# A change to a kernel

A Trainium2 kernel in raw Bass. Each change is traced through the code before it is run; then its result is given, and at the end why.

## The inputs

From the reference program:

~~~python
kernel_name = 'mk_gnn_preln_d4_gnn_r16_1c521f'
~~~

The reference program's inputs, by name, type and shape:

~~~text
x: float32 [3125, 256]
src: int32 [103125]
dst: int32 [103125]
edge_attr_18: float32 [103125, 18]
edge_attr_64: float32 [103125, 64]
edge_type_8: int32 [103125]
edge_weight: float32 [103125]
L0_gnn_Wqkv: float32 [256, 512]
L0_gnn_bqkv: float32 [512]
L0_gnn_Wk_rpe: float32 [18, 128]
L0_gnn_bk_rpe: float32 [128]
L0_gnn_Wq_rpe: float32 [18, 128]
L0_gnn_bq_rpe: float32 [128]
L1_gnn_Wq: float32 [256, 256]
L1_gnn_bq: float32 [256]
L1_gnn_Wk: float32 [256, 256]
L1_gnn_bk: float32 [256]
L1_gnn_Wv: float32 [256, 256]
L1_gnn_bv: float32 [256]
L1_gnn_We: float32 [64, 32]
L1_gnn_be: float32 [32]
L1_gnn_Wo: float32 [256, 256]
L1_gnn_bo: float32 [256]
L1_gnn_ln1_g: float32 [256]
L1_gnn_ln1_b: float32 [256]
L1_gnn_ln2_g: float32 [256]
L1_gnn_ln2_b: float32 [256]
L1_gnn_W1: float32 [256, 1024]
L1_gnn_b1: float32 [1024]
L1_gnn_W2: float32 [1024, 256]
L1_gnn_b2: float32 [256]
L1_gnn_alpha: float32 [1]
L1_gnn_beta: float32 [1]
L2_gnn_weight: float32 [8, 256, 256]
L2_gnn_gamma: float32 [256]
L2_gnn_beta: float32 [256]
L3_gnn_W: float32 [256, 256]
L3_gnn_attn_l: float32 [4, 64]
L3_gnn_attn_r: float32 [4, 64]
L3_gnn_bias: float32 [256]
~~~

## The kernel

This version passes the check below. Parts that the changes do not touch are left out, as marked.

~~~python
from contextlib import ExitStack, contextmanager
import concourse.bass as bass
from concourse import mybir
F32 = mybir.dt.float32
BF16 = mybir.dt.bfloat16
I32 = mybir.dt.int32
ALU = mybir.AluOpType
ACT = mybir.ActivationFunctionType
AX_X = mybir.AxisListType.X
P = 128
N, DIM, E = 3125, 256, 103125
BN = P - 2
NB = -(-N // BN)
NR = NB * BN
LAST = N - (NB - 1) * BN
G = 8
DUOS = G // 2
TI = 808
ISTEPS = TI // G
DUO = 2 * P
T = 856
# ... lines 22 to 27 left out
TB = -(-T // P)
# ... lines 29 to 34 left out
LN_EPS = 1e-5
class Order:
    def __init__(self, label, attrs, width, **words):
        self.label, self.attrs, self.width, self.words = label, attrs, width, words
# ... lines 39 to 43 left out
        self.out_width = DIM + 2 * heads
@contextmanager
def phase(nc, label):
    sems = []
    with ExitStack() as ctx:
        class Ph:
            @staticmethod
            def sbuf(name, shape, dt=F32):
                return ctx.enter_context(nc.sbuf_tensor(f"{label}_{name}", shape, dt))
            @staticmethod
            def sem(name):
                s = nc.alloc_semaphore(f"{label}_{name}")
                sems.append(s)
                return s
            @staticmethod
            def block():
                return nc.Block()
# ... lines 61 to 76 left out
                def link(ins):
                    n[0] += 1
                    ins.then_inc(pool_step, 1)
                    pool.wait_ge(pool_step, n[0])
# ... lines 81 to 111 left out
def sort_all(nc, C, A, x, by_src, by_dst, projected, kv0, q0):
    ps = C.psum
    ROUND = 4
# ... lines 115 to 118 left out
    H = projected.shape[1]
    FA = A["edge_attr_64"].shape[1]
# ... lines 121 to 139 left out
    with phase(nc, "sort") as ph:
        src_i, dst_i, type_i = (ph.sbuf(name, [P, TI], I32) for name in ("src_i", "dst_i", "type_i"))
        weight = ph.sbuf("weight", [P, TI])
# ... lines 143 to 163 left out
        behind = ph.sbuf("behind", [NB, T // 2])
# ... lines 165 to 170 left out
        earlier = ph.sbuf("earlier", [P, 2, P], BF16)
# ... lines 172 to 181 left out
        feat = ph.sbuf("feat", [P, ROUND, G, FA])
# ... lines 183 to 185 left out
        stats = ph.sbuf("stats", [P, 6])
        moments = ph.sbuf("moments", [P, 2])
        root = ph.sbuf("root", [P, 3])
        shift = ph.sbuf("shift", [P, 1])
# ... lines 190 to 200 left out
        weights_in = ph.sem("weights_in")
        dve_step = ph.sem("dve_step")
        made = [0]
        def link(dve, ins):
            made[0] += 1
            ins.then_inc(dve_step, 1)
            dve.wait_ge(dve_step, made[0])
        with ph.block() as block:
            @block.gpsimd
            def _(pool):
                for (tile, _), pad in zip(loads, (N, N, 0, 0.0)):
                    pool.memset(tile[:], pad).then_inc(filled, 1)
                pool.memset(duo_w[:], 0.0).then_inc(filled, 1)
                pool.memset(keys_of[0].rec[:], 0.0).then_inc(filled, 1)
                pool.memset(keys_of[1].rec[:], 0.0).then_inc(filled, 1)
                pool.iota(duo_i[:], pattern=[[DUO, T // 2]], base=0, channel_multiplier=0).then_inc(filled, 1)
                for K in keys_of:
                    pool.memset(K.seg_prev[:], 0.0).then_inc(filled, 1)
                    pool.memset(K.seg_head[:], 0.0).then_inc(filled, 1)
            @block.scalar
            def _(act):
                for order in C.orders:
                    act.dma_start(order.rec[0:EP].rearrange("(s p c) w -> p s (c w)", p=P, c=G),
                                  order.blank[:].rearrange("p c w -> p (c w)").unsqueeze(1).to_broadcast([P, STEPS, G * order.width])
                                  ).then_inc(order.blanked, 16)
# ... lines 226 to 263 left out
        sums = ph.sem("sums")
# ... lines 265 to 471 left out
                    def turn(j, b, h):
                        act.wait_ge(turned, at(j, b)(2, h + 1))
                        act.copy(hot_hi_t[:, b % 2, 4 * h:4 * h + 4, :], ps[0:NB, 0, :].rearrange("k (c e) -> k c e", c=4)
                                 ).then_inc(turned_copied, 1)
# ... lines 476 to 536 left out
                    def turn(j, b, h):
                        pe.wait_ge(hot_ready, at(j, b)(2, 2))
                        if not opening(j, b, 1) or h:
                            pe.wait_ge(turned_copied, at(j, b)(2, h))
                        for c in range(4):
                            last = pe.matmul(ps[0:NB, 0, P * c:P * c + P], hot_hi[:, b % 2, 4 * h + c, :], C.ident_b[:],
                                             start=True, stop=True)
                        last.then_inc(turned, 1)
# ... lines 545 to 628 left out
            def _(dve):
                lay_out(dve, by_dst, ps[0:NB, SPARE, 0:P], 1)
                dve.wait_ge(weights_in, 64)
                dve.wait_ge(x_in, 32)
                dve.tensor_scalar(qkv_b[:, 0:QW], qkv_b[:, 0:QW], QSCALE, None, ALU.mult)
            @block.tensor
            def _(pe):
                lay_out_sums(pe, 1)
        moments_ready = ph.sem("moments_ready")
        moments_begun = ph.sem("moments_begun")
        root_done = ph.sem("root_done")
        shift_ready = ph.sem("shift_ready")
# ... lines 641 to 734 left out
        with ph.block() as block:
            @block.sync
            def _(sp):
                with nc.allow_non_contiguous_dma(reason="one word per tile"):
                    for i, K in enumerate(keys_of):
                        O = K.order
# ... lines 741 to 759 left out
            def _(pe):
                for i, K in enumerate(keys_of):
                    pe.wait_ge(cont_step, 2 * i + 2)
                    for k in range(TB):
                        last = pe.matmul(ps[:, 2 * i + k // 4, P * (k % 4):P * (k % 4) + P],
                                         K.order.cont_key[:, k:k + 1].to_broadcast([P, P]), C.ident[:], start=True, stop=True)
                    last.then_inc(cont_rows, 1)
class Consts:
    pass
def make_constants(nc, ctx):
    def sb(name, shape, dt=F32):
        return ctx.enter_context(nc.sbuf_tensor(name, shape, dt))
    C = Consts()
    C.psum = ctx.enter_context(nc.psum_tensor("banks", [P, 8, 512], F32))
    C.ident, C.ident_b = sb("ident", [P, P]), sb("ident_b", [P, P], BF16)
    C.lower, C.upper = sb("lower", [P, P]), sb("upper", [P, P])
    C.ones, C.to_next = sb("ones", [P, P]), sb("to_next", [P, P])
    C.zeros_b = sb("zeros_b", [P, P], BF16)
    C.iota, C.iota_i, C.iota_b = sb("iota", [P, P]), sb("iota_i", [P, P], I32), sb("iota_b", [P, P], BF16)
    C.columns, C.minus_p = sb("columns", [P, 2, P]), sb("minus_p", [P, 1])
    return C
def make_order(nc, ctx, label, attrs, width, **words):
    def sb(name, shape, dt=F32):
        return ctx.enter_context(nc.sbuf_tensor(f"{label}_{name}", shape, dt))
    O = Order(label, attrs, width, **words)
    O.rec = nc.dram_tensor(f"{label}_records", (EP, width), F32, kind="Internal").ap()
# ... lines 786 to 789 left out
    O.blanked = nc.alloc_semaphore(f"{label}_blanked")
# ... lines 791 to 794 left out
def edge_layer(nc, C, L, label, tab, q, acc, weights):
    kind, H, O, koff = L.kind, L.heads, L.order, L.koff
    MW, OW, ps = L.msg_width, L.out_width, C.psum
# ... lines 798 to 808 left out
    UNROLL = 12
# ... lines 810 to 840 left out
    with phase(nc, label) as ph:
# ... lines 842 to 870 left out
        weights_in = ph.sem("weights_in")
# ... lines 872 to 894 left out
        summed = ph.sem("summed")
        sums_copied = ph.sem("sums_copied")
        ends_out = ph.sem("ends_out")
        added = ph.sem("added")
# ... lines 899 to 903 left out
        with ph.block() as block:
# ... lines 905 to 1183 left out
            def _(dve):
# ... lines 1185 to 1297 left out
                def body(j, b):
                    inside = b < size(j)
                    older, oldest, gone = (lagging(j, b, lag) for lag in (1, 2, 3))
                    here = (j, b) if inside else None
# ... lines 1302 to 1304 left out
                    blocks = blocks_of(dve, O, *gone, UNROLL) if gone else None
# ... lines 1306 to 1336 left out
def relation_sums(nc, C, O, label, tab, acc):
# ... lines 1338 to 1340 left out
    ps = C.psum
    BUFS = BUFS2
# ... lines 1343 to 1352 left out
    with phase(nc, label) as ph:
        rec = ph.sbuf("rec", [P, BUFS, G, RW])
        reci = rec[:].bitcast(I32)
        rows = ph.sbuf("rows", [P, BUFS, G, DIM])
# ... lines 1357 to 1362 left out
        summed = ph.sem("summed")
        added = ph.sem("added")
        with ph.block() as block:
            @block.sync
            def _(sp):
                records = O.rec.rearrange("(t p) w -> p t w", p=P)
                def body(j, b, ahead):
                    sp.wait_ge(summed, (j * BUFS + b) * PAIRS - (BUFS - 1) * PAIRS) if not (isinstance(j, int) and j == 0) else None
                    sp.dma_start(rec[:, b], records[:, bass.ds(j * (BUFS * G) + b * G, G), word0:O.width]).then_inc(rec_in[b], 16)
                steps(sp, body)
            @block.gpsimd
            def _(pool):
                def body(j, b, ahead):
                    pool.wait_ge(rec_in[b], j * 16 + 16)
                    pool.sem_inc(gathers_begun, 1)
                    for c in range(G):
                        pool.indirect_dma_start(rows[:, b, c, :], None, tab,
                                                bass.IndirectOffsetOnAxis(ap=reci[:, b, c, idx:idx + 1], axis=0)
                                                ).then_inc(gathered[b][c // 4], 16)
                steps(pool, body)
            @block.tensor
            def _(pe):
                def body(j, b, ahead):
                    n = at(j, b)
                    pe.wait_ge(hot_ready, n(1, 1))
                    for m in range(PAIRS):
                        if m % 2 == 0:
                            pe.wait_ge(gathered[b][m // 2], j * 64 + 64)
                        if not (isinstance(j, int) and j == 0 and b == 0):
                            pe.wait_ge(added, n(PAIRS, m) - (PAIRS - 1))
# ... lines 1393 to 1395 left out
                        last.then_inc(summed, 1)
                steps(pe, body)
            @block.vector
            def _(dve):
                dve.tensor_copy(ps[:, 7, 0:P], C.iota[:]).then_inc(cleared, 1)
                dve.wait_ge(cleared, 1)
                def one_hot(j, b):
                    if not (isinstance(j, int) and j == 0):
                        dve.wait_ge(summed, at(j, b)(PAIRS, 0) - (BUFS - 1) * PAIRS)
# ... lines 1405 to 1408 left out
                dve.memset(acc[:], 0.0).then_inc(cleared, 1)
                dve.wait_ge(cleared, 2)
                def body(j, b, ahead):
# ... lines 1412 to 1414 left out
                    blocks = blocks_of(dve, O, j, b, BUFS)
                    for m in range(PAIRS):
                        dve.wait_ge(summed, n(PAIRS, m + 1))
                        if not (isinstance(j, int) and j == 0 and b == 0 and m == 0):
                            dve.wait_ge(added, n(PAIRS, m))
# ... lines 1420 to 1426 stand in the diff
    dh = DIM // H
    GROUP = 5
    GROUPS = NB // GROUP
    with phase(nc, label) as ph:
        conts = ph.sbuf("conts", [P, TB, CW])
        left = ph.sbuf("left", [P, TB, CW])
        parts = ph.sbuf("parts", [P, 3, TB, CW], BF16)
        pick = ph.sbuf("pick", [P, GROUP, TB, P], BF16)
        node_id = ph.sbuf("node_id", [P, GROUP, P])
# ... lines 1436 to 1439 left out
        factor = ph.sbuf("factor", [P, TB, H])
        below = ph.sbuf("below", [P, TB, H])
        count = ph.sbuf("count", [P, 3, GROUP])
        shift = ph.sbuf("shift", [P, 2, GROUP, H])
        most = ph.sbuf("most", [P, GROUP, H])
# ... lines 1445 to 1451 stand in the diff
        conts_scaled = ph.sem("conts_scaled")
        exp_done = ph.sem("exp_done")
        dve_step = ph.sem("dve_step")
        back_in = ph.sem("back_in")
        pick_ready = ph.sem("pick_ready")
        ids_moved = ph.sem("ids_moved")
        conts_summed = ph.sem("conts_summed")
        def picks(dve, j):
            first = isinstance(j, int) and j == 0
            for b in range(GROUP):
                if not first:
                    dve.wait_ge(conts_summed, j * GROUP + (b + 1 - GROUP))
                    if b == 0:
                        dve.wait_ge(ids_moved, j)
                dve.tensor_tensor(pick[:, b], node_id[:, b, :].unsqueeze(1).to_broadcast([P, TB, P]),
                                  bc(O.cont_key[:], P), ALU.is_equal).then_inc(pick_ready, 1)
            dve.wait_ge(pick_ready, j * GROUP + GROUP)
            dve.tensor_scalar(node_id[:], node_id[:], float(GROUP * BN), None, ALU.add).then_inc(ids_moved, 1)
        with ph.block() as block:
# ... lines 1471 to 1482 stand in the diff
            @block.tensor
            def _(pe):
                pe.wait_ge(conts_in, 32)
                for k in range(TB):
                    last = pe.transpose(ps[0:H, k // 4, P * (k % 4):P * (k % 4) + P], conts[:, k, MW:MW + H], C.ident[:])
                last.then_inc(max_turned, 1)
                pe.wait_ge(row_ready, 1)
                for k in range(TB):
                    last = pe.transpose(ps[:, 2, H * k:H * k + H], max_row[:, P * k:P * k + P], C.ident[0:H, 0:H])
                last.then_inc(max_turned, 1)
            @block.scalar
            def _(act):
                act.wait_ge(conts_scaled, 1)
                act.activation(factor[:], below[:], ACT.Exp).then_inc(exp_done, 1)
            @block.vector
            def _(dve):
                made = [0]
                def link(ins):
                    made[0] += 1
                    ins.then_inc(dve_step, 1)
                    dve.wait_ge(dve_step, made[0])
# ... lines 1504 to 1516 left out
                turned = ps[:, 2, 0:TB * H].rearrange("p (k h) -> p k h", k=TB)
                dve.tensor_tensor(below[:], conts[:, :, MW:MW + H], turned, ALU.subtract).then_inc(conts_scaled, 1)
# ... lines 1519 to 1526 left out
                link(dve.tensor_tensor(left[:], conts[:], parts[:, 0], ALU.subtract))
                link(dve.tensor_copy(parts[:, 1], left[:]))
                link(dve.tensor_tensor(conts[:], left[:], parts[:, 1], ALU.subtract))
                link(dve.tensor_copy(parts[:, 2], conts[:]))
        more_copied = ph.sem("more_copied")
        copies_begun = ph.sem("copies_begun")
        shift_ready = ph.sem("shift_ready")
        scale_ready = ph.sem("scale_ready")
# ... lines 1535 to 1540 stand in the diff
                    first = isinstance(j, int) and j == 0
                    for b in range(GROUP):
                        pe.wait_ge(pick_ready, j * GROUP + b + 1)
                        if not first:
                            pe.wait_ge(more_copied, j * GROUP + (b + 1 - GROUP))
                        for k in range(TB):
# ... lines 1547 to 1551 left out
            def _(act):
                for j in repeated(act, GROUPS):
                    for b in range(GROUP):
                        act.wait_ge(conts_summed, j * GROUP + b + 1)
                        act.sem_inc(copies_begun, 1)
                        act.copy(more[:, bass.ds(j * GROUP + b, 1), :].rearrange("p o w -> p (o w)"), ps[:, 3 + b, 0:CW]
                                 ).then_inc(more_copied, 1)
                    act.wait_ge(shift_ready, j * 2 + 2)
                    act.activation(scale[:], shift[:], ACT.Exp).then_inc(scale_ready, 1)
            @block.vector
            def _(dve):
                def body(j):
                    done = [0]
                    def link(ins):
                        done[0] += 1
                        ins.then_inc(post_step, 1)
                        dve.wait_ge(post_step, j * LINKS + done[0])
                    group = bass.ds(j * GROUP, GROUP)
                    own, far = home[:, group, :], more[:, group, :]
                    heads = lambda t: t[:, :, 0:DIM].rearrange("p b (h d) -> p b h d", h=H)
                    dve.wait_ge(more_copied, j * GROUP + GROUP)
# ... lines 1573 to 1578 left out
                    dve.tensor_tensor(shift[:, 0], own[:, :, MW:MW + H], most[:], ALU.subtract).then_inc(shift_ready, 1)
                    dve.tensor_tensor(shift[:, 1], shift[:, 1], most[:], ALU.subtract).then_inc(shift_ready, 1)
                    dve.wait_ge(scale_ready, j + 1)
                    dve.tensor_tensor(dens[:, 0], own[:, :, DIM:MW], scale[:, 0], ALU.mult)
                    link(dve.tensor_tensor(dens[:, 1], far[:, :, DIM:MW], scale[:, 1], ALU.mult))
                    link(dve.scalar_tensor_tensor(out=most[:], in0=dens[:, 0], scalar=DEN_EPS, in1=dens[:, 1], op0=ALU.add, op1=ALU.add))
                    link(dve.reciprocal(inverse[:, 0], most[:]))
                    link(dve.tensor_tensor(inverse[:, 1], inverse[:, 0], bc(O.has_edges[:, group], H), ALU.mult))
                    dve.tensor_tensor(dens[:, 0], scale[:, 0], inverse[:, 1], ALU.mult)
                    link(dve.tensor_tensor(dens[:, 1], scale[:, 1], inverse[:, 1], ALU.mult))
                    dve.tensor_tensor(heads(own), heads(own), bc(dens[:, 0], dh), ALU.mult)
                    link(dve.tensor_tensor(heads(far), heads(far), bc(dens[:, 1], dh), ALU.mult))
                    into = home if add else target
                    last = dve.tensor_tensor(into[:, group, 0:DIM], own[:, :, 0:DIM], far[:, :, 0:DIM], ALU.add)
                    if add:
# ... lines 1594 to 1599 stand in the diff
                body(GROUPS - 1)
def blocks_ahead(eng, body):
    for j in repeated(eng, NB // 2):
        body(j, 0, (j, 1))
        body(j, 1, (j + 1, 0))
    body(NB // 2, 0, None)
def layer_norm(nc, C, label, src, dst, affine=None, relu=True, kept=None):
    with phase(nc, label) as ph:
        stats = ph.sbuf("stats", [P, NB, 6])
        moments = ph.sbuf("moments", [P, NB, 2])
        root = ph.sbuf("root", [P, 3, NB])
        shift = ph.sbuf("shift", [P, NB])
# ... lines 1612 to 1615 left out
        dve_step = ph.sem("dve_step")
        root_done = ph.sem("root_done")
        scale_ready = ph.sem("scale_ready")
        normed = ph.sem("normed")
        with ph.block() as block:
            @block.sync
            def _(sp):
                if kept is not None:
                    sp.dma_start(kept, src[:]).then_inc(src_kept, 16)
                    sp.wait_ge(src_kept, 16)
                if affine is not None:
                    for i, v in enumerate(affine):
                        sp.dma_start(gb[:, i, :], v.rearrange("(o n) -> o n", o=1).to_broadcast([P, DIM])).then_inc(vectors_in, 16)
            @block.scalar
            def _(act):
                act.wait_ge(dve_step, 3)
                act.activation(root[:, 1, :], root[:, 0, :], ACT.Sqrt).then_inc(root_done, 1)
                act.wait_ge(scale_ready, 1)
                for b in range(NB):
                    act.activation(dst[:, b, :], src[:, b, :], ACT.Relu if relu else ACT.Identity,
                                   bias=shift[:, b:b + 1], scale=root[:, 2, b:b + 1]).then_inc(normed, 1)
            @block.vector
            def _(dve):
                for b in range(NB):
                    last = dve.bn_stats(out=stats[:, b, :], in_=src[:, b, :])
                last.then_inc(dve_step, 1)
# ... lines 1642 to 1656 left out
                for b0 in range(0, NB, 5):
                    part = dst[:, b0:b0 + 5, :]
# ... lines 1659 to 1663 left out
def project(nc, C, label, src, parts, scales, stores, resident=None, scores=None, key_add=None):
    ps = C.psum
    total = sum(w.shape[1] for w, _ in parts)
    banks = [(c, min(c + 512, total)) for c in range(0, total, 512)]
# ... lines 1668 to 1670 left out
    with phase(nc, label) as ph:
        weight = ph.sbuf("weight", [P, 2, total])
        cur = ph.sbuf("cur", [P, 2, DIM])
        cur_t = ph.sbuf("cur_t", [P, 2, 2, P])
        stage = ph.sbuf("stage", [P, 2, total])
        if biased:
            bias = ph.sbuf("bias", [P, total])
        if key_add is not None:
            key_more = ph.sbuf("key_more", [P, key_add[0].shape[0]])
        if scores is not None:
            att = ph.sbuf("att", [P, 2, DIM])
            att_prod = ph.sbuf("att_prod", [P, 2, DIM])
            att_sum = ph.sbuf("att_sum", [P, 2, scores[1]])
        weights_in = ph.sem("weights_in")
        bias_scaled = ph.sem("bias_scaled")
        cur_ready = ph.sem("cur_ready")
        turned = ph.sem("turned")
        turned_copied = ph.sem("turned_copied")
        mult_done = ph.sem("mult_done")
        staged = ph.sem("staged")
        stored = [ph.sem(f"stored{h}") for h in range(2)]
# ... lines 1692 to 1703 left out
        with ph.block() as block:
# ... lines 1705 to 1731 left out
            def evacuate(eng, j, h, scale_add):
# ... lines 1733 to 1780 left out
                def turn(j, h):
                    pe.wait_ge(cur_ready, at(j, h)(1, 1))
                    for k in range(2):
                        last = pe.transpose(ps[:, h, P * k:P * k + P], cur[:, h, P * k:P * k + P], C.ident[:])
                    last.then_inc(turned, 1)
# ... lines 1786 to 1805 left out
                def copy_turned(j, h):
                    act.wait_ge(turned, at(j, h)(1, 1))
                    act.copy(cur_t[:, h], ps[:, h, 0:2 * P].rearrange("p (k e) -> p k e", k=2)).then_inc(turned_copied, 1)
# ... lines 1809 to 1816 left out
def output_projection(nc, C, label, src, into, w_dram, b_dram, alpha_dram):
    ps = C.psum
    with phase(nc, label) as ph:
        weight = ph.sbuf("weight", [P, 2, DIM])
        bias = ph.sbuf("bias", [P, DIM])
# ... lines 1822 to 1824 left out
        weights_in = ph.sem("weights_in")
        bias_step = ph.sem("bias_step")
        cur_ready = ph.sem("cur_ready")
        turned = ph.sem("turned")
        turned_copied = ph.sem("turned_copied")
        mult_done = ph.sem("mult_done")
        added = ph.sem("added")
        def at(j, h):
            return lambda k, o: j * (2 * k) + (h * k + o)
        with ph.block() as block:
            @block.sync
            def _(sp):
                sp.dma_start(weight[:], w_dram.rearrange("(k p) n -> p k n", p=P)).then_inc(weights_in, 16)
                sp.dma_start(bias[:], b_dram.rearrange("(o n) -> o n", o=1).to_broadcast([P, DIM])).then_inc(weights_in, 16)
                sp.dma_start(alpha[:], alpha_dram.rearrange("(o n) -> o n", o=1).to_broadcast([P, 1])).then_inc(weights_in, 16)
# ... lines 1840 to 1860 left out
            def _(pe):
                pe.wait_ge(weights_in, 48)
                def turn(j, h):
                    pe.wait_ge(cur_ready, at(j, h)(1, 1))
                    for k in range(2):
                        last = pe.transpose(ps[:, h, P * k:P * k + P], cur[:, h, P * k:P * k + P], C.ident[:])
                    last.then_inc(turned, 1)
# ... lines 1868 to 1881 left out
            def _(act):
                def copy_turned(j, h):
                    act.wait_ge(turned, at(j, h)(1, 1))
                    act.copy(cur_t[:, h], ps[:, h, 0:2 * P].rearrange("p (k e) -> p k e", k=2)).then_inc(turned_copied, 1)
# ... lines 1886 to 1891 left out
def feed_forward(nc, C, label, src, y, x, w1, b1, w2, b2, beta_dram):
    ps = C.psum
# ... lines 1894 to 1896 left out
    with phase(nc, label) as ph:
# ... lines 1898 to 1905 left out
        weights_in = ph.sem("weights_in")
        cur_ready = ph.sem("cur_ready")
        turned = ph.sem("turned")
        turned_copied = ph.sem("turned_copied")
        hidden_mult = ph.sem("hidden_mult")
        hidden_ready = ph.sem("hidden_ready")
        mult_done = ph.sem("mult_done")
# ... lines 1913 to 1917 left out
        with ph.block() as block:
            @block.sync
            def _(sp):
                sp.dma_start(weight1[:], w1.rearrange("(k p) n -> p k n", p=P)).then_inc(weights_in, 16)
                sp.dma_start(weight2[:], w2.rearrange("(k p) n -> p k n", p=P)).then_inc(weights_in, 16)
                with nc.allow_non_contiguous_dma(reason="a bias per partition"):
                    for f in range(FB):
                        sp.dma_start(bias1[:, f:f + 1], b1[f * P:f * P + P].rearrange("(p o) -> p o", o=1)).then_inc(weights_in, 16)
                sp.dma_start(bias2[:], b2.rearrange("(o n) -> o n", o=1)).then_inc(weights_in, 16)
                sp.dma_start(beta[:], beta_dram.rearrange("(o n) -> o n", o=1).to_broadcast([P, 1])).then_inc(weights_in, 16)
# ... lines 1928 to 1948 left out
            def _(pe):
                pe.wait_ge(weights_in, loads)
                def turn(j, h):
                    pe.wait_ge(cur_ready, at(j, h)(1, 1))
                    for k in range(2):
                        last = pe.transpose(ps[:, h, P * k:P * k + P], cur[:, h, P * k:P * k + P], C.ident[:])
                    last.then_inc(turned, 1)
                def hide(j, h):
                    n = at(j, h)
                    pe.wait_ge(turned_copied, n(1, 1))
# ... lines 1959 to 1968 left out
                def body(j, h, ahead):
# ... lines 1970 to 1981 left out
                    last.then_inc(mult_done, 1)
                blocks_ahead(pe, body)
            @block.scalar
            def _(act):
                def front(j, h):
                    n = at(j, h)
                    act.wait_ge(turned, n(1, 1))
                    act.copy(cur_t[:, h], ps[:, h, 0:2 * P].rearrange("p (k e) -> p k e", k=2)).then_inc(turned_copied, 1)
                    if not first(j, h, 2):
                        act.wait_ge(mult_done, n(1, 0) - 1)
                    for f in range(FB):
                        if f % FH == 0:
                            act.wait_ge(hidden_mult, n(2, f // FH + 1))
                        act.activation(hidden[:, h, f, :], ps[:, 2 + 2 * h + f // FH, P * (f % FH):P * (f % FH) + P], ACT.Gelu,
                                       bias=bias1[:, f:f + 1]).then_inc(hidden_ready, 1)
                act.wait_ge(weights_in, loads)
                front(0, 0)
                def body(j, h, ahead):
# ... lines 2000 to 2020 stand in the diff
                pool.memset(valid[:], 1.0).then_inc(valid_set, 1)
                pool.wait_ge(valid_set, 1)
                pool.affine_select(out=valid[:], in_=valid[:], compare_op=ALU.is_gt, fill=0.0, base=LAST,
                                   pattern=[[0, 1]], channel_multiplier=-1).then_inc(valid_set, 1)
            @block.sync
# ... lines 2026 to 2084 stand in the diff
        with ph.block() as block:
            @block.sync
            def _(sp):
                sp.dma_start(dst, src).then_inc(moved, 16)
                sp.wait_ge(moved, 16)
def build(nc, A, out):
    with ExitStack() as ctx:
        C = make_constants(nc, ctx)
        by_src = make_order(nc, ctx, "by_src", 18, 24, one=18, seg=19, lo=20, idx=21)
        by_dst = make_order(nc, ctx, "by_dst", 32, 40, seg=32, lo=33, idx=34, rel=35, weight=36)
        C.orders = (by_src, by_dst)
        x = ctx.enter_context(nc.sbuf_tensor("x", [P, NB, DIM], F32))
# ... lines 2097 to 2099 left out
        C.ends = table("ends", TB * P, DIM + 2 * 16)
        H0 = 16
        kv0 = table("kv0", NR, P + DIM)
        L = Layer(0, H0, by_src, P, P)
        with nc.sbuf_tensor("acc0", [P, NB, L.out_width], F32) as acc:
            with nc.sbuf_tensor("q0", [P, NB, P], F32) as q:
# ... lines 2106 to 2112 left out
        L = Layer(1, H1, by_dst, DIM, DIM)
        with nc.sbuf_tensor("acc1", [P, NB, L.out_width], F32) as acc:
            with nc.sbuf_tensor("h1", [P, NB, DIM], F32) as h, nc.sbuf_tensor("hn1", [P, NB, DIM], F32) as hn:
# ... lines 2116 to 2122 left out
            with nc.sbuf_tensor("att1", [P, NB, DIM], F32) as att:
                combine(nc, C, L, "combine1", acc, att, False, again=[(x_kept, x)])
                with nc.sbuf_tensor("h1_again", [P, NB, DIM], F32) as h:
                    keep_in_dram(nc, "h1_in", h_kept, h[:])
                    output_projection(nc, C, "out_proj1", att, h, A["L1_gnn_Wo"], A["L1_gnn_bo"], A["L1_gnn_alpha"])
                    layer_norm(nc, C, "norm1b", h, att, (A["L1_gnn_ln2_g"], A["L1_gnn_ln2_b"]), relu=False)
                    feed_forward(nc, C, "ff1", att, h, x, A["L1_gnn_W1"], A["L1_gnn_b1"], A["L1_gnn_W2"], A["L1_gnn_b2"],
                                 A["L1_gnn_beta"])
        R = A["L2_gnn_weight"].shape[0]
        rel = table("rel2", NR * R, DIM)
        with nc.sbuf_tensor("h2", [P, NB, DIM], F32) as h:
            layer_norm(nc, C, "norm2", x, h)
            wide_rel = rel.rearrange("(n r) w -> n (r w)", r=R)
# ... lines 2136 to 2157 stand in the diff
        "L1_gnn_Wo", "L1_gnn_bo", "L1_gnn_ln1_g", "L1_gnn_ln1_b", "L1_gnn_ln2_g", "L1_gnn_ln2_b",
        "L1_gnn_W1", "L1_gnn_b1", "L1_gnn_W2", "L1_gnn_b2", "L1_gnn_alpha", "L1_gnn_beta",
        "L2_gnn_weight", "L2_gnn_gamma", "L2_gnn_beta", "L3_gnn_W", "L3_gnn_attn_l", "L3_gnn_attn_r", "L3_gnn_bias"]
def kernel(**inputs):
    import numpy as _np
# ... lines 2163 to 2175 left out
~~~

## The check

Each version is built for the chip and then run in the instruction-level simulator with its race detector on. The run must end, and the outputs must be finite and agree with the reference within bounds. A version can fail by a data race, a semaphore race, a deadlock, NaN or inf, wrong values, a read of memory that it has not written, or a refusal by the build. The simulator fills memory that was never written with NaN and refuses most reads of bytes that still belong to an earlier tile.

## Change 1, to the kernel above

~~~diff
--- before.py
+++ after.py
@@ -1420,7 +1420,7 @@
                         part = acc[:, bass.ds(blocks[m], 1), :].rearrange("p o w -> p (o w)")
                         dve.tensor_tensor(part, ps[:, m, 0:DIM], part, ALU.add).then_inc(added, 1)
                 steps(dve, body)
-def combine(nc, C, L, label, home, target, add, again=()):
+def combine(nc, C, L, label, home, target, add, again=(), result=None):
     H, O, MW, OW, ps = L.heads, L.order, L.msg_width, L.out_width, C.psum
     CW = OW + 1
     CNT = OW
@@ -1445,7 +1445,13 @@
         dens = ph.sbuf("dens", [P, 2, GROUP, H])
         inverse = ph.sbuf("inverse", [P, 2, GROUP, H])
         scale = ph.sbuf("scale", [P, 2, GROUP, H])
+        if result is not None:
+            bias = ph.sbuf("bias", [P, DIM])
         cleared = ph.sem("cleared")
+        bias_in = ph.sem("bias_in")
+        bias_added = ph.sem("bias_added")
+        group_done = ph.sem("group_done")
+        stored = ph.sem("stored")
         conts_in = ph.sem("conts_in")
         max_turned = ph.sem("max_turned")
         row_ready = ph.sem("row_ready")
@@ -1471,12 +1477,19 @@
             @block.gpsimd
             def _(pool):
                 pool.memset(conts[:, TB - 1, :], 0.0).then_inc(cleared, 1)
+                if result is not None:
+                    pool.wait_ge(bias_in, 16)
+                    for g in range(GROUPS):
+                        group = target[:, GROUP * g:GROUP * g + GROUP, :]
+                        pool.tensor_tensor(group, group, bias[:].unsqueeze(1).to_broadcast([P, GROUP, DIM]), ALU.add).then_inc(bias_added, 1)
             @block.sync
             def _(sp):
                 sp.wait_ge(cleared, 1)
                 sp.dma_start(conts[:, 0:TB - 1, 0:OW],
                              C.ends[0:(TB - 1) * P, 0:OW].rearrange("(b p) w -> p b w", p=P)).then_inc(conts_in, 16)
                 sp.dma_start(conts[0:TLAST, TB - 1, 0:OW], C.ends[(TB - 1) * P:T, 0:OW]).then_inc(conts_in, 16)
+                if result is not None:
+                    sp.dma_start(bias[:], result[0].rearrange("(o n) -> o n", o=1).to_broadcast([P, DIM])).then_inc(bias_in, 16)
                 for kept, tile in again:
                     sp.dma_start(tile[:], kept).then_inc(back_in, 16)
                     sp.wait_ge(back_in, 16)
@@ -1535,6 +1548,17 @@
         post_step = ph.sem("post_step")
         LINKS = 12 + bool(add)
         with ph.block() as block:
+            if result is not None:
+                @block.sync
+                def _(sp):
+                    out = result[1]
+                    for g in range(GROUPS):
+                        b0, blocks = g * GROUP, GROUP - (g == GROUPS - 1)
+                        sp.wait_ge(group_done, g + 1)
+                        sp.dma_start(out[b0 * BN:(b0 + blocks) * BN].rearrange("(b p) w -> p b w", p=BN), target[0:BN, b0:b0 + blocks, :]
+                                     ).then_inc(stored, 16)
+                    sp.dma_start(out[(NB - 1) * BN:N], target[0:LAST, NB - 1, :]).then_inc(stored, 16)
+                    sp.wait_ge(stored, 16 * (GROUPS + 1))
             @block.tensor
             def _(pe):
                 for j in repeated(pe, GROUPS):
@@ -1594,6 +1618,7 @@
                         link(last)
                         last = dve.tensor_tensor(target[:, group, :], target[:, group, :], own[:, :, 0:DIM], ALU.add)
                     link(last)
+                    dve.sem_inc(group_done, 1)
                 for j in repeated(dve, GROUPS - 1):
                     picks(dve, j + 1)
                     body(j)
@@ -2000,21 +2025,61 @@
                     if ahead:
                         front(*ahead)
                 blocks_ahead(act, body)
-def batch_norm(nc, C, label, agg, x, gamma_dram, beta_dram):
+def batch_norm_and_tables(nc, C, label, agg, x, right, feat, gamma_dram, beta_dram, w_dram, att_l_dram, att_r_dram):
     ps = C.psum
+    H = att_l_dram.shape[0]
+    DH = DIM // H
+    WIDE = DIM + 2 * H
+    GROUP = 5
+    GROUPS = NB // GROUP
+    SUM, SQUARES, TURNED, PRODUCT = 0, 1, 2, 4
+    def members(g):
+        return range(GROUP * g, GROUP * g + GROUP)
     with phase(nc, label) as ph:
         square = ph.sbuf("square", [P, NB, DIM])
         valid = ph.sbuf("valid", [P, 1])
         vecs = ph.sbuf("vecs", [P, 2, DIM])
         mean = ph.sbuf("mean", [P, DIM])
         var = ph.sbuf("var", [P, DIM])
-        root = ph.sbuf("root", [P, DIM])
+        spread = ph.sbuf("spread", [P, DIM])
         coef = ph.sbuf("coef", [P, 2, DIM])
+        weight = ph.sbuf("weight", [P, 2, WIDE])
+        att = ph.sbuf("att", [P, 2, DIM])
+        att_prod = ph.sbuf("att_prod", [P, 2, 2, DIM])
+        stats = ph.sbuf("stats", [P, NB, 6])
+        moments = ph.sbuf("moments", [P, NB, 2])
+        root = ph.sbuf("root", [P, 3, NB])
+        shift = ph.sbuf("shift", [P, NB])
+        h = ph.sbuf("h", [P, 3, DIM])
+        h_t = ph.sbuf("h_t", [P, 2, 2, P])
+        stage = ph.sbuf("stage", [P, 3, H + DIM])
         valid_set = ph.sem("valid_set")
         vecs_in = ph.sem("vecs_in")
-        dve_step = ph.sem("dve_step")
+        weights_in = ph.sem("weights_in")
+        masked = ph.sem("masked")
+        weight_step = ph.sem("weight_step")
         summed = ph.sem("summed")
+        mean_ready = ph.sem("mean_ready")
+        centred = ph.sem("centred")
+        squared = ph.sem("squared")
+        var_ready = ph.sem("var_ready")
+        spread_done = ph.sem("spread_done")
+        coef_step = ph.sem("coef_step")
+        scaled = ph.sem("scaled")
+        added = ph.sem("added")
+        measured = ph.sem("measured")
+        aggregated = ph.sem("aggregated")
+        var_kept = ph.sem("var_kept")
         root_done = ph.sem("root_done")
+        inverse_ready = ph.sem("inverse_ready")
+        shift_ready = ph.sem("shift_ready")
+        h_ready = ph.sem("h_ready")
+        turned = ph.sem("turned")
+        turned_copied = ph.sem("turned_copied")
+        mult_done = ph.sem("mult_done")
+        staged = ph.sem("staged")
+        right_kept = ph.sem("right_kept")
+        stored = [ph.sem(f"stored{u}") for u in range(3)]
         with ph.block() as block:
             @block.gpsimd
             def _(pool):
@@ -2026,59 +2091,156 @@
             def _(sp):
                 for i, v in enumerate((gamma_dram, beta_dram)):
                     sp.dma_start(vecs[:, i, :], v.rearrange("(o n) -> o n", o=1).to_broadcast([P, DIM])).then_inc(vecs_in, 16)
+                sp.dma_start(weight[:, :, H:H + DIM], w_dram.rearrange("(k p) n -> p k n", p=P)).then_inc(weights_in, 16)
+                for i, v in enumerate((att_l_dram, att_r_dram)):
+                    sp.dma_start(att[:, i, :], v.rearrange("h d -> (h d)").rearrange("(o n) -> o n", o=1).to_broadcast([P, DIM])
+                                 ).then_inc(weights_in, 16)
+                for b in range(NB):
+                    sp.wait_ge(staged, b + 1)
+                    sp.dma_start(feat[b * BN:b * BN + BN, :], stage[0:BN, b % 3, :]).then_inc(stored[b % 3], 16)
+                for u in range(3):
+                    sp.wait_ge(stored[u], 16 * len(range(u, NB, 3)))
             @block.tensor
             def _(pe):
-                for i, tile in enumerate((agg, square)):
-                    pe.wait_ge(dve_step, (1, 5)[i])
-                    for b in range(NB):
-                        last = pe.matmul(ps[:, i, 0:DIM], C.ones[0:BN, :], tile[0:BN, b, :], start=(b == 0), stop=(b == NB - 1))
-                    last.then_inc(summed, 1)
+                pe.wait_ge(masked, 1)
+                for b in range(NB):
+                    last = pe.matmul(ps[:, SUM, 0:DIM], C.ones[0:BN, :], agg[0:BN, b, :], start=(b == 0), stop=(b == NB - 1))
+                last.then_inc(summed, 1)
+                for g in range(GROUPS):
+                    pe.wait_ge(squared, g + 1)
+                    for b in members(g):
+                        last = pe.matmul(ps[:, SQUARES, 0:DIM], C.ones[0:BN, :], square[0:BN, b, :], start=(b == 0), stop=(b == NB - 1))
+                last.then_inc(summed, 1)
+                def turn(b):
+                    pe.wait_ge(h_ready, b + 1)
+                    if b >= 2:
+                        pe.wait_ge(turned_copied, b - 1)
+                    for k in range(2):
+                        last = pe.transpose(ps[:, TURNED + b % 2, P * k:P * k + P], h[:, b % 3, P * k:P * k + P], C.ident[:])
+                    last.then_inc(turned, 1)
+                pe.wait_ge(weight_step, 4)
+                turn(0)
+                for b in range(NB):
+                    if b + 1 < NB:
+                        turn(b + 1)
+                    pe.wait_ge(turned_copied, b + 1)
+                    if b >= 4:
+                        pe.wait_ge(staged, b - 3)
+                        pe.wait_ge(right_kept, b - 3)
+                    for k in range(2):
+                        last = pe.matmul(ps[:, PRODUCT + b % 4, 0:WIDE], h_t[:, b % 2, k, :], weight[:, k, :], start=(k == 0), stop=(k == 1))
+                    last.then_inc(mult_done, 1)
             @block.scalar
             def _(act):
-                act.wait_ge(dve_step, 6)
-                act.activation(root[:], var[:], ACT.Sqrt).then_inc(root_done, 1)
+                for g in range(GROUPS):
+                    act.wait_ge(centred, g + 1)
+                    act.activation(square[:, GROUP * g:GROUP * g + GROUP, :], agg[:, GROUP * g:GROUP * g + GROUP, :], ACT.Square
+                                   ).then_inc(squared, 1)
+                act.wait_ge(var_ready, 1)
+                act.activation(spread[:], var[:], ACT.Sqrt).then_inc(spread_done, 1)
+                def roots(g):
+                    act.wait_ge(var_kept, g + 1)
+                    group = slice(GROUP * g, GROUP * g + GROUP)
+                    act.activation(root[:, 1, group], root[:, 0, group], ACT.Sqrt).then_inc(root_done, 1)
+                def norm(b):
+                    act.wait_ge(shift_ready, b // GROUP + 1)
+                    if b >= 3:
+                        act.wait_ge(turned, b - 2)
+                    act.activation(h[:, b % 3, :], x[:, b, :], ACT.Relu, bias=shift[:, b:b + 1], scale=root[:, 2, b:b + 1]
+                                   ).then_inc(h_ready, 1)
+                def copy_turned(b):
+                    act.wait_ge(turned, b + 1)
+                    if b >= 2:
+                        act.wait_ge(mult_done, b - 1)
+                    act.copy(h_t[:, b % 2], ps[:, TURNED + b % 2, 0:2 * P].rearrange("p (k e) -> p k e", k=2)).then_inc(turned_copied, 1)
+                def evacuate(b):
+                    act.wait_ge(mult_done, b + 1)
+                    if b >= 3:
+                        act.wait_ge(stored[b % 3], 16 * (b // 3))
+                    act.copy(stage[:, b % 3, :], ps[:, PRODUCT + b % 4, 0:H + DIM]).then_inc(staged, 1)
+                roots(0)
+                roots(1)
+                for b in range(NB + 2):
+                    if b < NB:
+                        if b % GROUP == 0 and b > 0 and b // GROUP + 1 < GROUPS:
+                            roots(b // GROUP + 1)
+                        norm(b)
+                    if 1 <= b <= NB:
+                        copy_turned(b - 1)
+                    if b >= 2:
+                        evacuate(b - 2)
             @block.vector
             def _(dve):
-                made = [0]
-                def link(ins):
-                    made[0] += 1
-                    ins.then_inc(dve_step, 1)
-                    dve.wait_ge(dve_step, made[0])
                 last_block = agg[:, NB - 1, :]
-                wide = lambda t: t.unsqueeze(1).to_broadcast([P, NB, DIM])
+                wide = lambda t, n: t.unsqueeze(1).to_broadcast([P, n, DIM])
                 dve.wait_ge(valid_set, 2)
-                link(dve.tensor_scalar(last_block, last_block, valid[:], None, ALU.mult))
+                dve.tensor_scalar(last_block, last_block, valid[:], None, ALU.mult).then_inc(masked, 1)
+                dve.wait_ge(vecs_in, 32)
+                dve.tensor_tensor(x[:], x[:], wide(vecs[:, 1, :], NB), ALU.add).then_inc(coef_step, 1)
+                dve.wait_ge(weights_in, 48)
+                for i in range(2):
+                    dve.tensor_tensor(att_prod[:, i], weight[:, :, H:H + DIM], att[:, i, :].unsqueeze(1).to_broadcast([P, 2, DIM]), ALU.mult
+                                      ).then_inc(weight_step, 1)
+                dve.wait_ge(weight_step, 2)
+                for i, c0 in enumerate((0, H + DIM)):
+                    dve.tensor_reduce(weight[:, :, c0:c0 + H], att_prod[:, i].rearrange("p k (h d) -> p k h d", h=H), AX_X, ALU.add
+                                      ).then_inc(weight_step, 1)
                 dve.wait_ge(summed, 1)
-                link(dve.tensor_scalar(mean[:], ps[:, 0, 0:DIM], 1.0 / N, None, ALU.mult))
-                link(dve.tensor_tensor(agg[:], agg[:], wide(mean[:]), ALU.subtract))
-                link(dve.tensor_scalar(last_block, last_block, valid[:], None, ALU.mult))
-                link(dve.tensor_tensor(square[:], agg[:], agg[:], ALU.mult))
+                dve.tensor_scalar(mean[:], ps[:, SUM, 0:DIM], 1.0 / N, None, ALU.mult).then_inc(mean_ready, 1)
+                dve.wait_ge(mean_ready, 1)
+                for g in range(GROUPS):
+                    part = agg[:, GROUP * g:GROUP * g + GROUP, :]
+                    last = dve.tensor_tensor(part, part, wide(mean[:], GROUP), ALU.subtract)
+                    if g < GROUPS - 1:
+                        last.then_inc(centred, 1)
+                last.then_inc(mean_ready, 1)
+                dve.wait_ge(mean_ready, 2)
+                dve.tensor_scalar(last_block, last_block, valid[:], None, ALU.mult).then_inc(centred, 1)
                 dve.wait_ge(summed, 2)
-                link(dve.tensor_scalar(var[:], ps[:, 1, 0:DIM], 1.0 / N, LN_EPS, ALU.mult, ALU.add))
-                dve.wait_ge(root_done, 1)
-                link(dve.reciprocal(coef[:, 0, :], root[:]))
-                dve.wait_ge(vecs_in, 32)
-                link(dve.tensor_tensor(coef[:, 1, :], coef[:, 0, :], vecs[:, 0, :], ALU.mult))
-                link(dve.tensor_tensor(agg[:], agg[:], wide(coef[:, 1, :]), ALU.mult))
-                link(dve.tensor_tensor(agg[:], agg[:], wide(vecs[:, 1, :]), ALU.add))
-                dve.tensor_tensor(x[:], x[:], agg[:], ALU.add)
-def store_out(nc, C, x, bias_dram, out):
-    with phase(nc, "store_out") as ph:
-        bias = ph.sbuf("bias", [P, DIM])
-        bias_in, added, stored = ph.sem("bias_in"), ph.sem("added"), ph.sem("stored")
-        with ph.block() as block:
-            @block.vector
-            def _(dve):
-                dve.wait_ge(bias_in, 16)
-                dve.tensor_tensor(x[:], x[:], bias[:].unsqueeze(1).to_broadcast([P, NB, DIM]), ALU.add).then_inc(added, 1)
-            @block.sync
-            def _(sp):
-                full = (NB - 1) * BN
-                sp.dma_start(bias[:], bias_dram.rearrange("(o n) -> o n", o=1).to_broadcast([P, DIM])).then_inc(bias_in, 16)
-                sp.wait_ge(added, 1)
-                sp.dma_start(out[0:full].rearrange("(b p) w -> p b w", p=BN), x[0:BN, 0:NB - 1, :]).then_inc(stored, 16)
-                sp.dma_start(out[full:N], x[0:LAST, NB - 1, :]).then_inc(stored, 16)
-                sp.wait_ge(stored, 32)
+                dve.tensor_scalar(var[:], ps[:, SQUARES, 0:DIM], 1.0 / N, LN_EPS, ALU.mult, ALU.add).then_inc(var_ready, 1)
+                dve.wait_ge(spread_done, 1)
+                dve.reciprocal(coef[:, 0, :], spread[:]).then_inc(coef_step, 1)
+                dve.wait_ge(coef_step, 2)
+                dve.tensor_tensor(coef[:, 1, :], coef[:, 0, :], vecs[:, 0, :], ALU.mult).then_inc(coef_step, 1)
+                dve.wait_ge(coef_step, 3)
+                dve.wait_ge(centred, GROUPS)
+                def keep_right(b):
+                    dve.wait_ge(mult_done, b + 1)
+                    dve.tensor_copy(right[:, b, :], ps[:, PRODUCT + b % 4, H + DIM:WIDE]).then_inc(right_kept, 1)
+                for s in range(GROUPS + 2):
+                    g = s - 1
+                    here, there = slice(GROUP * s, GROUP * s + GROUP), slice(GROUP * g, GROUP * g + GROUP)
+                    behind = slice(GROUP * (s - 2), GROUP * (s - 1))
+                    if s < GROUPS:
+                        dve.tensor_tensor(agg[:, here, :], agg[:, here, :], wide(coef[:, 1, :], GROUP), ALU.mult).then_inc(scaled, 1)
+                    if 0 <= g < GROUPS:
+                        dve.wait_ge(added, g + 1)
+                        for b in members(g):
+                            last = dve.bn_stats(out=stats[:, b, :], in_=x[:, b, :])
+                        last.then_inc(measured, 1)
+                    if s < GROUPS:
+                        dve.wait_ge(scaled, s + 1)
+                        dve.tensor_tensor(x[:, here, :], x[:, here, :], agg[:, here, :], ALU.add).then_inc(added, 1)
+                    if 0 <= g < GROUPS:
+                        dve.wait_ge(measured, g + 1)
+                        for b in members(g):
+                            last = dve.bn_aggr(out=moments[:, b, :], in_=stats[:, b, :])
+                        last.then_inc(aggregated, 1)
+                    if s >= 2:
+                        dve.wait_ge(root_done, s - 1)
+                        dve.reciprocal(root[:, 2, behind], root[:, 1, behind]).then_inc(inverse_ready, 1)
+                    if 0 <= g < GROUPS:
+                        dve.wait_ge(aggregated, g + 1)
+                        dve.tensor_scalar(root[:, 0, there], moments[:, there, 1], LN_EPS, None, ALU.add).then_inc(var_kept, 1)
+                    if s >= 2:
+                        dve.wait_ge(inverse_ready, s - 1)
+                        dve.scalar_tensor_tensor(out=shift[:, behind], in0=moments[:, behind, 0], scalar=-1.0, in1=root[:, 2, behind],
+                                                 op0=ALU.mult, op1=ALU.mult).then_inc(shift_ready, 1)
+                    if s >= 3:
+                        for b in members(s - 3):
+                            keep_right(b)
+                for b in members(GROUPS - 1):
+                    keep_right(b)
 def keep_in_dram(nc, label, src, dst):
     with phase(nc, label) as ph:
         moved = ph.sem("moved")
@@ -2136,22 +2298,17 @@
             project(nc, C, "tables2", h, [(A["L2_gnn_weight"][r], None) for r in range(R)],
                     [(c, c + 512, 1.0) for c in range(0, R * DIM, 512)],
                     lambda rows, stage, sums: [(wide_rel[rows, :], stage)])
-        with nc.sbuf_tensor("agg2", [P, NB, DIM], F32) as agg:
-            relation_sums(nc, C, by_dst, "edges2", rel, agg)
-            batch_norm(nc, C, "batch_norm2", agg, x, A["L2_gnn_gamma"], A["L2_gnn_beta"])
         H3 = A["L3_gnn_attn_l"].shape[0]
         feat = table("feat3", NR, H3 + DIM)
         L = Layer(3, H3, by_dst, H3, H3)
-        with nc.sbuf_tensor("acc3", [P, NB, L.out_width], F32) as acc:
-            with nc.sbuf_tensor("right3", [P, NB, H3], F32) as right:
-                with nc.sbuf_tensor("h3", [P, NB, DIM], F32) as h:
-                    layer_norm(nc, C, "norm3", x, h)
-                    project(nc, C, "tables3", h, [(A["L3_gnn_W"], None)], [(0, DIM, 1.0)],
-                            lambda rows, stage, sums: [(feat[rows, H3:], stage), (feat[rows, 0:H3], sums)],
-                            resident=right, scores=((A["L3_gnn_attn_l"], A["L3_gnn_attn_r"]), H3))
+        with nc.sbuf_tensor("right3", [P, NB, H3], F32) as right:
+            with nc.sbuf_tensor("agg2", [P, NB, DIM], F32) as agg:
+                relation_sums(nc, C, by_dst, "edges2", rel, agg)
+                batch_norm_and_tables(nc, C, "tables3", agg, x, right, feat, A["L2_gnn_gamma"], A["L2_gnn_beta"],
+                                      A["L3_gnn_W"], A["L3_gnn_attn_l"], A["L3_gnn_attn_r"])
+            with nc.sbuf_tensor("acc3", [P, NB, L.out_width], F32) as acc:
                 edge_layer(nc, C, L, "edges3", feat, right, acc, [])
-            combine(nc, C, L, "combine3", acc, x, True)
-        store_out(nc, C, x, A["L3_gnn_bias"], out)
+                combine(nc, C, L, "combine3", acc, x, True, result=(A["L3_gnn_bias"], out))
 _INS = ["x", "src", "dst", "edge_attr_18", "edge_attr_64", "edge_type_8", "edge_weight",
         "L0_gnn_Wqkv", "L0_gnn_bqkv", "L0_gnn_Wk_rpe", "L0_gnn_bk_rpe", "L0_gnn_Wq_rpe", "L0_gnn_bq_rpe",
         "L1_gnn_Wq", "L1_gnn_bq", "L1_gnn_Wk", "L1_gnn_bk", "L1_gnn_Wv", "L1_gnn_bv", "L1_gnn_We", "L1_gnn_be",
~~~

### Trace

1. Hunks in order.
- `combine` gains `result=None`; SBUF `bias` [128,256]; semaphores `bias_in`, `bias_added`, `group_done`, `stored`.
- First block of `combine`: Pool adds `bias` into `target` per group; SP loads `bias`.
- Second block: SP stores `target` to `out` per group; DVE `body` gains `dve.sem_inc(group_done, 1)`.
- `batch_norm` becomes `batch_norm_and_tables`: batch norm, layer norm and projection fused; banks 0, 1, 2-3, 4-7; buffers `h` (3 slots), `h_t` (2), `stage` (3); `store_out` removed.
- `build`: `right3` now outlives `agg2`; `norm3` and `project` calls dropped.
Constants: BN=126, NB=25, LAST=3125-3024=101, GROUPS=5.

2. Bias in `combine3`. Pool waits `bias_in` 16, then updates `target` (x) in five disjoint groups, all SBUF fp32. In the printed first block no other engine touches x, and `again` is empty. `bias_added` is never waited on, so the order against DVE's later add to `target` rests on the block's end. Bias before the sum gives x+bias+own, the same total. In the other `combine` calls the four new semaphores are allocated and only `group_done` counts.

3. Stores. `link(last)` waits `post_step` for the write of `target[:, group, :]`, and `sem_inc(group_done)` follows that wait, so the data is complete. g=0: rows 0:630, blocks 0:5. g=4: blocks=4, rows 2520:3024; the tail stores rows 3024:3125 from block 24, after the wait `group_done` 5. Six DMAs, one wait at 96, the full total. No later DVE write meets a stored group.

4. First half of the fused kernel. PE waits `masked` 1, sums into bank 0, `summed`=1. DVE waits `summed` 1 before reading bank 0 and before centring `agg`. `centred` gets 1..4 from the subtractions and 5 from the mask, which waits `mean_ready` 2. ACT squares group g after `centred` g+1; PE sums into bank 1 after `squared` g+1. `dve.wait_ge(summed, 2)` therefore lies after all of ACT's reads of `agg`, which closes the later `agg` scaling. `coef_step`: 1 from the beta add, 2 from the reciprocal, 3 from the product; wait 2 covers the x write. `weights_in` is waited at 48 and `vecs_in` at 32, both totals. Weight columns 0:H and H+DIM:WIDE are written by the two reduces, with PE held by `weight_step` 4. The arithmetic x+beta+agg*coef equals the old form.

5. DVE loop. s=0: scale group 0, wait `scaled` 1, add. s=1: scale 1, wait `added` 1, stats 0, add 1, wait `measured` 1, aggr 0, wait `aggregated` 1, `var_kept` 1. s=2: wait `root_done` 1, reciprocal group 0, `var_kept` 2, `shift_ready` 1. ACT's `roots(0)`, `roots(1)` need `var_kept` 1 and 2, given at s=1 and s=2. At s=6 the wait is `root_done` 5, and group 4's shift follows. Every read of `stats`, `moments`, `root`, `shift` has its writer behind a wait.

6. Deadlock? `roots(g)` for g≥2 runs at ACT trip b=5(g-1). `roots(2)` at b=5 needs `var_kept` 3, given at s=3 before the `keep_right` calls. Trips 0-4 evacuate blocks 0..2, with no `right_kept` need. `keep_right(0..4)` at s=3: `keep_right(4)` needs matmul 4, which needs `right_kept` 1 (just given), `staged` 1, `turn(5)` hence `norm(5)` hence `shift_ready` 2 (s=3, earlier), and `copy_turned(4)` at trip 5. All are available. s=4 waits `root_done` 3 (trip 5). `keep_right(9)` needs `norm(10)`, preceded by `roots(3)`, needing `var_kept` 4 and `shift_ready` 3, both from s=4 earlier. s=5 and s=6 repeat the pattern: `roots(4)` at b=15 needs `var_kept` 5, given at s=5. Within ACT, `evacuate(b-2)` needs matmul b-2, which follows `turn(b-1)` and `copy_turned(b-2)`, both satisfied by earlier trips. No cycle appears.

7. Slot reuse. `h[b%3]`: `norm(3)` waits `turned` 1, turn 0 done. Bank 2+b%2: `turn(2)` waits `turned_copied` 1. `h_t[b%2]`: `copy_turned(2)` waits `mult_done` 1. `stage[b%3]`: `evacuate(3)` waits `stored[0]` 16; `evacuate(24)` waits 128, eight earlier stores; one DMA in flight per semaphore. Final waits: 144, 128, 128. Bank 4+b%4: matmul 4 waits `staged` 1 and `right_kept` 1, both readers of block 0. These close.

8. Two readers of one product bank. `evacuate(b)` has ACT read `ps[:, PRODUCT + b % 4, 0:H + DIM]` after `mult_done` b+1 and `stored`. `keep_right(b)` has DVE read `ps[:, PRODUCT + b % 4, H + DIM:WIDE]` after `mult_done` b+1 only. Is either ordered behind the other? DVE never waits `staged`; ACT never waits `right_kept`. For b=0: `evacuate(0)` is at ACT trip 2. `keep_right(0)` is at the end of s=3, whose ACT dependency is `root_done` 2, from `roots(1)` issued before trip 0. In the other direction, ACT trip 2 depends on `shift_ready` 1 from s=2, before `keep_right(0)`. So both reads of bank 4, all four quadrants, hang on the same `mult_done` 1 with nothing between them. For b=4: `keep_right(4)` and `evacuate(4)` (trip 6) both wake on `mult_done` 5, bank 4 again; for b=24 both wake on `mult_done` 25. The Trainium skill, "PSUM — Partial Sum Buffer", states that ScalarE and VectorE on one bank and quadrant at once collide, read against read included, even on disjoint columns, with wrong data read. Since DVE from s=3 on waits on `mult_done` at the end of each s, the overlap is likely also close in time. This is an unguarded bank conflict. The removed `project` evacuation lines are left out, so how it shared banks is not shown.

9. Space, per partition. x 25600, `agg` 25600, `square` 25600; for H=16 as an upper figure from `ends`: `right` 1600, `weight` 2304, `stage` 3264; `vecs`, `coef`, `att`, `h_t` 2048 each, `att_prod` 4096, `h` 3072, `mean`, `var`, `spread` 3072, statistics 1200. About 104 KB plus constants and order tiles, far below 208 KiB. During `edges3` the live set is x, `right3`, `acc3`, as before. WIDE ≤ 288 fits a 512-column bank.

10. Operands. `h_t[:, b%2, k, :]` is [128,128] stationary, `weight[:, k, :]` contiguous moving; `start` on k=0 opens one group per bank. The scores h·(W·att summed per head) equal (hW·att) summed, up to rounding. `stage` holds left scores then features, matching `feat[:, 0:H3]` and `feat[:, H3:]`. All 128 partitions of `right` are written by `keep_right`. The phase uses 27 new or kept semaphores, small against the 256 on the core, of which some are reserved.

11. Weighing. Steps 3-7 close their waits, slots and cycles. The one open fault is step 8: ACT's and DVE's unordered reads of the same product bank, missing an order on every schedule, first at block 0 in bank 4. The Pool bias add of step 2 comes later and rests on the block boundary. The forecast is a data race reported as a PSUM bank conflict in `tables3`.

Verdict before the run: it fails with a data race (chance of passing: 17 in 100).

### Result

The version failed with a data race.

~~~text
PsumBankConflict: PSUM bank conflict (core 0): DVE READ(banks) and the earlier Activation READ(banks) both use PSUM bank 4, partitions 0-31, and nothing orders them: the earlier instruction is Activation instruction #8618 and engine DVE is only synchronized with Activation instructions through #8615.
Prior Instruction I-31405 : ACT TensorCopy wait:S[tables3_mult_done]>=1 out=[dt.float32@tables3_stage_set:[[780, 128], [1, 260]]] in=[dt.float32@banks_set+2048:[[4096, 128], [1, 260]]]  update:S[tables3_staged]++1
Current Instruction I-31710 : DVE TensorCopy wait:S[tables3_mult_done]>=1 out=[dt.float32@right3_set:[[100, 128], [1, 4]]] in=[dt.float32@banks_set+2308:[[4096, 128], [1, 4]]]  update:S[tables3_right_kept]++1
~~~

## Trying a fix

Step 8 found this fault. ACT's I-31405 is `evacuate(0)` and DVE's I-31710 is `keep_right(0)`: both wait only `tables3_mult_done` 1 and read bank 4, columns 0:260 and 260:264. `keep_right(b)` has to follow `staged` b+1, which also covers blocks 1 to 24.

~~~diff
--- before.py
+++ after.py
@@ -2206,4 +2206,5 @@
                 dve.wait_ge(centred, GROUPS)
                 def keep_right(b):
+                    dve.wait_ge(staged, b + 1)
                     dve.wait_ge(mult_done, b + 1)
                     dve.tensor_copy(right[:, b, :], ps[:, PRODUCT + b % 4, H + DIM:WIDE]).then_inc(right_kept, 1)
~~~

Each DVE read of a product bank now follows ACT's read, and `right_kept` still holds PE off. The new risk is a cycle: `keep_right(4)` needs ACT trip 6, hence `roots(2)` and `norm(6)`, which need `var_kept` 3 and `shift_ready` 2, both given earlier in s=3. The later groups repeat this, up to trip 26. No buffer or semaphore is added. What remains is a second fault in the unrun part, such as the `combine3` stores. Chance of passing: 86 in 100.

The patched version passed the check.

The run confirms that the order which step 8 found missing was the fault, and bears out the deadlock walk; the patched version was not run on a chip. The patch cures the fault: DVE's read of each product bank now follows ACT's. It gives up any chance for DVE to copy the `right` columns before ACT's copy. `keep_right`'s wait on `mult_done` and PE's wait on `staged` b-3 are now implied by other waits, and harmless. No other place to mend shows.

## Why change 1 failed

The deciding rule is the one that step 8 takes from the Trainium skill, "PSUM — Partial Sum Buffer". By that page an overlap also raises status 1004, with a smaller share of wrong data for smaller reads; whether these two overlap in time on a chip is not run. Before the change, the printed `batch_norm` had DVE as its sole PSUM reader, and ACT read `var` in SBUF. How `project` shared its banks is left out.

The trace in hindsight. Step 8 decided it, naming the pair, block 0 and bank 4. Step 10 is false in "27 new or kept semaphores": 26 single ones plus three `stored` make 29. Step 8's "whose ACT dependency is `root_done` 2" stops short: through `mult_done` 1 and PE's wait on `turned_copied` 1, DVE also follows `copy_turned(0)`, which stands three ACT instructions ahead of `evacuate(0)` and fits #8615 against #8618. Its closeness in time was a guess. Step 9 took H=16 as a bound; the message gives H=4, WIDE=264. Step 2 rested on the block's end; the patched version leaves `combine` as the change made it, so the simulator accepts that order. The trace named no second fault, and the run showed none.

To carry over. When two engines access one PSUM bank and quadrant, as where one matmul result is split between a ScalarE reader and a VectorE reader, check that one access is ordered behind the other, directly or through a chain of waits. A shared wait on the matmul and disjoint columns of the same bank and quadrant do not keep them apart.
